# A change to a kernel

A Trainium2 kernel in raw Bass. Each change is traced through the code before it is run; then its result is given, and at the end why.

## The inputs

From the reference program:

~~~python
kernel_name = 'mk_gps_d1_gnn_r8_e2f42a'
~~~

The reference program's inputs, by name, type and shape:

~~~text
x: float32 [6250, 256]
src: int32 [200000]
dst: int32 [200000]
L0_gnn_W0: float32 [256, 256]
L0_gnn_b0: float32 [256]
L0_gnn_g0: float32 [256]
L0_gnn_beta0: float32 [256]
L0_gnn_W1: float32 [256, 256]
L0_gnn_b1: float32 [256]
L0_gnn_g1: float32 [256]
L0_gnn_beta1: float32 [256]
L0_mix_w_qkv: float32 [1536, 256]
L0_mix_w_out: float32 [256, 512]
L0_mix_b_out: float32 [256]
L0_ffn_Wr: float32 [256, 8]
L0_ffn_br: float32 [8]
L0_ffn_W1: float32 [8, 256, 512]
L0_ffn_b1: float32 [8, 512]
L0_ffn_W2: float32 [8, 512, 256]
L0_ffn_b2: float32 [8, 256]
L0_ffn_gamma: float32 [256]
L0_ffn_beta: float32 [256]
~~~

## The kernel

This version passes the check below. Parts that the changes do not touch are left out, as marked.

~~~python
from contextlib import ExitStack
import concourse.bass as bass
from concourse import mybir
F32 = mybir.dt.float32
F16 = mybir.dt.float16
I32 = mybir.dt.int32
I16 = mybir.dt.int16
U16 = mybir.dt.uint16
ALU = mybir.AluOpType
ACT = mybir.ActivationFunctionType
AX = mybir.AxisListType
P = 128
N = 6250
E = 200000
D = 256
DC = D // P
NT = 50
LAST = N // P
BLK = LAST + 1
NB = BLK + 1
EC = 1568
PAD_NODE = BLK * P
NCH = 1616
TW = 1632
GB = 8
SB = 16
SEGS = (64, 160, 576, 768)
SC = max(SEGS)
HB = NB // 2
NP = NT // 2
AW = D + 1
RW = 2 * D + 2
HEADS, DH = 8, 64
PAIRS = HEADS // 2
INNER = HEADS * DH
NE, F = 8, 512
FJ = 2 * F // P
EPS = 1e-5
X_SCALE = 2048.0
CAP = float(-(-N * 5 // (4 * NE)))
assert (E + (NB - 1) * (P - 1)) // P <= NCH and NCH % (2 * GB) == 0 and EC % (2 * SB) == 0
assert E <= P * EC and (E + (NB - 1) * (P - 1)) // P + -(-(P * EC - E) // P) <= TW
assert sum(SEGS) == EC and all(c % (2 * SB) == 0 for c in SEGS)
class Chain:
    def __init__(self, eng, sem):
        self.eng, self.sem, self.n, self.at = eng, sem, 0, 0
    def link(self, ins):
        ins.then_inc(self.sem, 1)
        self.n += 1
        self.eng.wait_ge(self.sem, self.at + self.n)
        if not isinstance(self.at, int):
            self.eng.nop(nofuse=True)
    def loop(self, count, links, body):
        first = self.n
        with self.eng.Fori(0, count) as i:
            self.at = i * links
            body(i)
            assert self.n - first == links, self.n - first
        self.at, self.n = 0, first + count * links
def pairs(eng, body):
    for p in range(2):
        body(p, p)
    with eng.Fori(1, (NP - 3) // 2) as i:
        for b in range(2):
            body(i * 2 + b, b)
    for p in range(NP - 3, NP):
        body(p, p % 2)
def gps_layer(nc, x, src, dst, w0, b0, g0, be0, w1, b1, g1, be1, wq, wkv, wo, bo,
              wr, br, fw1, fb1, fw2, fb2, ga, be, out):
    ctx = ExitStack()
    with ctx:
        def sb(name, shape, dt=F32):
            return ctx.enter_context(nc.sbuf_tensor(name, shape, dt))
        def sem(name):
            return ctx.enter_context(nc.semaphore(name))
        sorted_edges = nc.dram_tensor("sorted_edges", [P * TW, 1], I32, kind="Internal").ap()
        table = [nc.dram_tensor(f"table{n}", [NT * P, 2 * D], F16, kind="Internal").ap() for n in range(2)]
        xs = sb("xs", [P, NT * D])
        xn = sb("xn", [P, NT * D])
        agg = sb("agg", [P, NT * AW])
# ... lines 81 to 92 left out
        small = sb("small", [P, 320])
# ... lines 94 to 102 left out
        unscale_c = sb("unscale_c", [P, 2])
        fsc = sb("ffn_scales", [P, 8])
        aggi = agg[:, :].bitcast(I32)
        aggh = agg[:, :].bitcast(F16)
        e_src, e_dst = aggi[:, 0:EC], aggi[:, EC:2 * EC]
        e_pos, e_addr = agg[:, 2 * EC:3 * EC], aggi[:, 2 * EC:3 * EC]
        e_val = e_src
        e_blk = aggh[:, 6 * EC:7 * EC]
        e_mask = aggh[:, 7 * EC:8 * EC]
        e_scan = agg[:, 4 * EC:4 * EC + SC]
        m0 = 4 * EC + SC
        wkv_s = agg[:, m0:m0 + 2048]
        wq_s = agg[:, m0 + 2048:m0 + 3072]
        wo_s = agg[:, m0 + 3072:m0 + 4096]
        kv = agg[:, m0 + 4096:m0 + 5120]
        assert m0 + 5120 <= NT * AW
        ringf = ring[:, :, :, :].rearrange("p a b c -> p (a b c)").bitcast(F32)
        kv_sq = ringf[:, 0:1024]
        m_s = ringf[:, 1024:2048]
        dots_s = ringf[:, 2048:2560]
        zeros = ringf[:, 2560:3072]
        e_zero = ringf[:, 3072:3072 + SC // 2].bitcast(F16)
        e_sign = kv.bitcast(F16)[:, 0:EC]
        tri = ringf[:, 3456:3584]
        g_s = big[:, 0:512]
        gw = [big[:, 512:1024], big[:, 1024:1536]]
        gvec = [(big[:, 1536:1792], big[:, 1792:2048]), (big[:, 2048:2304], big[:, 2304:2560])]
        fw1_in, fw2_in = ringf[:, 0:2048], ringf[:, 2048:4096]
        w1p = big[:, 0:2048].bitcast(F16).rearrange("p (h c) -> p h c", h=2)
        w2p = big[:, 2048:4096].bitcast(F16).rearrange("p (h c) -> p h c", h=2)
        xfp = aggh.rearrange("p (t c) -> p t c", c=2 * AW)
        hid = [edst[:, n * 512:(n + 1) * 512].bitcast(F32) for n in range(2)]
        hp = ringf[:, 0:2048].bitcast(F16).rearrange("p (s h c) -> p s h c", s=4, h=2)
        fw_all = agg[:, 4 * EC + SC:4 * EC + SC + 4096]
        brow = [big[:, 2560:2816], big[:, 2816:3072]]
        b2two = xT[:, :, :].rearrange("p a b -> p (a b)")
        borow, b2row = big[0:1, 3072:3328], b2two[:, 0:D]
        stage = [big[:, 3328:3840], big[:, 0:512]]
        xTp = [xT[:, :, :].rearrange("p a b -> p (a b)"), ringf[:, 0:2 * D]]
        sel_f = sel[:, :, :, :].rearrange("p a b c -> p (a b c)").bitcast(F32)
        gab, beb = sel_f[:, 0:D], sel_f[:, D:2 * D]
        cnt = small[:, 0:NB]
        iota_b = small[:, 50:100]
        base = small[:, 100:150]
        nhalf = small[:, 150:200]
# ... lines 148 to 155 left out
        mean_s = ringf[:, 0:D]
        bank = [ctx.enter_context(nc.psum_tensor(f"bank{n}", [P, 512], F32)) for n in range(8)]
        def split(b):
            return sel[:, b, :, :].rearrange("p k c -> p (k c)").rearrange("p (t h d) -> p t h d", t=2, h=2)
        def two(ap):
            return ap.rearrange("p (t d) -> p t d", t=2)
        def both(ap):
            return ap.unsqueeze(1).to_broadcast([P, 2, D])
        def tile(buf, t, n=1):
            return buf[:, bass.ds(t * D, n * D)]
        s_edges, s_w, s_wmix, s_tabinit = sem("edges_in"), sem("weights_in"), sem("mix_weights_in"), sem("table_init")
        s_x = [sem(f"x_in{n}") for n in range(5)]
        s_const = sem("constants")
        s_pre = sem("pool_steps")
        s_cnt, s_tot, s_tot2, s_blkc, s_blkp = (sem("counts_ready"), sem("totals_ready"), sem("ends_column"),
                                                sem("chunk_compare"), sem("chunk_blocks"))
        s_endc, s_blkm = sem("block_ends"), sem("chunk_blocks_product")
        s_ci, s_sc = sem("chunk_iota"), sem("table_scales")
        s_rank = sem("segment_ranked")
        s_cin, s_sgn = sem("count_inputs"), sem("sign_sums")
        s_sidx = sem("scatter_indices")
        s_scat = [sem("scatter_even"), sem("scatter_odd")]
        s_back, s_tab = sem("sorted_back"), [[sem(f"table{l}_{p}_written") for p in ("even", "odd")] for l in range(2)]
        s_dve = sem("dve_chain")
        s_act = sem("act_chain")
        block = ctx.enter_context(nc.Block())
        s_sq1, s_rs1, s_nrm = sem("ln1_var"), sem("ln1_std"), sem("ln1_done")
        s_hi = [sem("table0_high"), sem("table1_high")]
        s_lo = [sem("table0_low"), sem("table1_low")]
        s_wc = sem("kv_weights_centred")
        s_mst, s_mtp, s_mxT, s_kvp, s_kvc, s_kvq, s_kvr, s_kvs, s_kn, s_dots = (
            sem("mix_staged"), sem("mix_transposed"), sem("mix_xT"), sem("kv_product"), sem("kv_copied"), sem("kv_squares"),
            sem("kv_var"), sem("kv_std"), sem("k_scaled"), sem("dots_added"))
        s_dd, s_mp, s_mc, s_gp, s_gc = (sem("dots_diag"), sem("m_product"), sem("m_copied"),
                                        sem("g_product"), sem("g_copied"))
        s_ost = sem("mixout_staged")
        s_otp, s_oxT, s_op, s_oa = sem("mixout_transposed"), sem("mixout_xT"), sem("mixout_product"), sem("mixout_added")
# ... lines 193 to 225 left out
        FN_GROUPS = LAST // 4
        assert LAST % 4 == 0
        @block.sync
        def _(sp):
            sp.dma_start(e_src, src).then_inc(s_edges, 16)
            sp.dma_start(e_dst, dst).then_inc(s_edges, 16)
            for n in range(5):
                w = NT // 5 * P
# ... lines 234 to 238 left out
            for l, (w, g, b, r) in enumerate(((w0, g0, be0, b0), (w1, g1, be1, b1))):
                sp.dma_start(gw[l].rearrange("p (c e) -> p c e", c=DC), w.rearrange("(c p) e -> p c e", p=P)).then_inc(s_w, 16)
                sp.dma_start(gvec[l][0], g.to_broadcast([P, D])).then_inc(s_w, 16)
                sp.dma_start(gvec[l][1], b.to_broadcast([P, D])).then_inc(s_w, 16)
                sp.dma_start(brow[l], r.to_broadcast([P, D])).then_inc(s_w, 16)
            sp.dma_start(borow, bo).then_inc(s_w, 16)
            sp.dma_start(wr_s[:, :].rearrange("p (c e) -> p c e", c=DC), wr.rearrange("(c p) e -> p c e", p=P)).then_inc(s_w, 16)
            sp.dma_start(br_s[:, :], br).then_inc(s_w, 16)
            def write_pair(l, p, b):
                sp.wait_ge(s_lo[l], p + 1)
                sp.dma_start(table[l][bass.ds(p * 2 * P, 2 * P), :].rearrange("(t p) c -> p t c", p=P),
                             sel[:, b, :, :].rearrange("p k c -> p (k c)").rearrange("p (t c) -> p t c", t=2)).then_inc(s_tab[l][b], 16)
            def write_table(l):
                with sp.Fori(0, NP // 2) as i:
                    for b in range(2):
                        write_pair(l, i * 2 + b, b)
                write_pair(l, NP - 1, 0)
            write_table(0)
            for n in range(4):
                if n == 0:
                    sp.wait_ge(s_oa, NP)
                else:
                    sp.wait_ge(s_wred, n)
# ... lines 262 to 271 left out
            for b in range(2):
                sp.wait_ge(s_scat[b], EC // 2 * 16)
            sp.dma_start(edst[:, :], sorted_edges.rearrange("(p c) o -> p (c o)", p=P)).then_inc(s_back, 16)
            write_table(1)
            sp.wait_ge(s_added[1], NCH + 4)
            sp.dma_start(gab, ga.to_broadcast([P, D])).then_inc(s_fvec, 16)
            sp.dma_start(beb, be.to_broadcast([P, D])).then_inc(s_fvec, 16)
            sp.wait_ge(s_pick, 1)
            _, chosen = nc.values_load_multi_w_load_instructions(small[0:1, 64:66].bitcast(I32), engines=(mybir.EngineType.SP,),
                                                                 min_val=0, max_val=NE - 1)
            for k, v in enumerate(chosen):
                sp.dma_start(fw1_in[:, k * 1024:(k + 1) * 1024].rearrange("p (c f) -> p c f", c=DC),
                             fw1[bass.ds(v, 1), :, :].rearrange("o (c p) f -> p (o c) f", p=P)).then_inc(s_fw1, 16)
                sp.dma_start(small[:, 80 + 4 * k:84 + 4 * k], fb1[bass.ds(v, 1), :, :].rearrange("o p c -> p (o c)")).then_inc(s_fw1, 16)
            for k, v in enumerate(chosen):
                sp.dma_start(fw2_in[:, k * 1024:(k + 1) * 1024].rearrange("p (c f) -> p c f", c=F // P),
                             fw2[bass.ds(v, 1), :, :].rearrange("o (c p) f -> p (o c) f", p=P)).then_inc(s_fw2, 16)
                sp.dma_start(b2two[:, k * D:(k + 1) * D], fb2[bass.ds(v, 1), :].to_broadcast([P, D])).then_inc(s_fw2, 16)
            with sp.Fori(0, FN_GROUPS) as g:
                sp.wait_ge(s_out, g + 1)
                sp.dma_start(out[bass.ds(g * 4 * P, 4 * P), :].rearrange("(t p) d -> p t d", p=P),
                             tile(xn, g * 4, 4).rearrange("p (t d) -> p t d", d=D)).then_inc(s_fdma, 16)
            sp.wait_ge(s_out, FN_GROUPS + 1)
            sp.dma_start(out[LAST * P:LAST * P + P, :], xn[:, LAST * D:LAST * D + D]).then_inc(s_fdma, 16)
            sp.wait_ge(s_fdma, 16 * (FN_GROUPS + 1))
        @block.gpsimd
        def _(pool):
            ch = Chain(pool, s_pre)
            pool.memset(small[:, :], 0.0).then_inc(s_const, 1)
            pool.wait_ge(s_const, 1)
            pool.iota(iota_b, [[1, NB]], base=0, channel_multiplier=0, allow_small_or_imprecise_dtypes=True).then_inc(s_const, 1)
            pool.memset(ones[:, :], 1.0).then_inc(s_const, 1)
            pool.iota(iota_p[:, :], [[1, P]], base=0, channel_multiplier=0, allow_small_or_imprecise_dtypes=True).then_inc(s_const, 1)
            ch.link(pool.memset(tri, 1.0))
            ch.link(pool.memset(ident[:, :], 0.0))
            ch.link(pool.memset(valid[:, :], 1.0))
            pool.affine_select(out=tri, in_=tri, compare_op=ALU.is_gt, fill=0.0, base=0,
                               pattern=[[1, P]], channel_multiplier=-1).then_inc(s_const, 1)
            pool.affine_select(out=ident[:, :], in_=ident[:, :], compare_op=ALU.not_equal, fill=1.0, base=0,
                               pattern=[[-1, P]], channel_multiplier=1).then_inc(s_const, 1)
            pool.affine_select(out=valid[:, :], in_=valid[:, :], compare_op=ALU.is_ge, fill=0.0, base=N - LAST * P - 1,
                               pattern=[[0, 1]], channel_multiplier=-1).then_inc(s_const, 1)
            pool.memset(eps_c[:, :], EPS).then_inc(s_const, 1)
            ch.link(pool.iota(edst[:, :], [[0, TW // 48], [1, 48]], base=0, channel_multiplier=48))
            ch.link(pool.tensor_scalar(edst[:, :], edst[:, :], 256.0, 128.0, op0=ALU.mult, op1=ALU.add))
            pool.dma_start(sorted_edges.rearrange("(p c) o -> p (c o)", p=P), edst[:, :]).then_inc(s_tabinit, 16)
            pool.iota(e_cmp, [[1, TW]], base=0, channel_multiplier=0, allow_small_or_imprecise_dtypes=True).then_inc(s_ci, 1)
            pool.wait_ge(s_tabinit, 16)
            def scatters(i, v):
                for b in range(2):
                    col = (i * 2 + b) * SB
                    if v:
                        pool.wait_ge(s_scat[b], i * (SB * 16))
                        pool.nop(nofuse=True)
                    pool.tensor_copy(idx_ring[:, b, :], e_addr[:, bass.ds(col, SB)]).then_inc(s_sidx, 1)
                    pool.tensor_copy(val_ring[:, b, :], e_val[:, bass.ds(col, SB)]).then_inc(s_sidx, 1)
                    pool.wait_ge(s_sidx, i * 4 + 2 * b + 2)
                    pool.nop(nofuse=True)
# ... lines 330 to 333 left out
            for n, cols in enumerate(SEGS):
                pool.wait_ge(s_rank, n + 1)
                if n == 0:
                    scatters(0, False)
# ... lines 338 to 342 left out
            for l in range(2):
                for b in range(2):
                    pool.wait_ge(s_tab[l][b], (NP + 1 - b) // 2 * 16)
                with pool.Fori(0, NCH // (2 * GB)) as i:
                    for b in range(2):
                        pool.wait_ge(s_gidx[l], i * 2 + b + 1)
                        pool.nop(nofuse=True)
                        for k in range(GB):
                            pool.indirect_dma_start(ring[:, b, k, 0:2 * D], None, table[l],
                                                    bass.IndirectOffsetOnAxis(ap=idx_ring[:, b, k:k + 1], axis=0)).then_inc(s_gath[l][b], 16)
                if l == 0:
                    pool.wait_ge(s_z[0], NP)
                    pool.memset(agg[:, :], 0.0).then_inc(s_zero, 1)
                with pool.Fori(0, NP) as p:
# ... lines 357 to 360 left out
            def xf_stage(p, b):
                pool.wait_ge(s_xf, p + 1)
                if not isinstance(p, int) or p >= 2:
                    pool.wait_ge(s_ft, p - 1)
                pool.nop(nofuse=True)
                pool.tensor_copy(stage[b], tile(xn, p * 2, 2)).then_inc(s_xc, 1)
            pairs(pool, xf_stage)
            pool.wait_ge(s_fvec, 32)
            with pool.Fori(0, NP) as p:
                pool.tensor_tensor(two(tile(xs, p * 2, 2)), two(tile(xs, p * 2, 2)), both(beb), op=ALU.add).then_inc(s_resb, 1)
            pool.wait_ge(s_xc, NP)
            pool.wait_ge(s_b2, 1)
            with pool.Fori(0, NP) as p:
                pool.tensor_tensor(two(tile(xn, p * 2, 2)), two(tile(xn, p * 2, 2)), both(b2row), op=ALU.add).then_inc(s_xfb, 1)
        @block.scalar
        def _(act):
            ch = Chain(act, s_act)
            act.wait_ge(s_const, 8)
            act.wait_ge(s_cin, 1)
            with act.Fori(0, (NB - HB) // 5) as i:
                for k in range(5):
                    b = i * 5 + k + HB
                    act.activation(e_sign, e_blk, ACT.Sign, bias=nhalf[:, bass.ds(b, 1)],
                                   accum_out=small[:, bass.ds(b + 200, 1)]).then_inc(s_act, 1)
                    act.wait_ge(s_act, i * 5 + k + 1)
                    act.nop(nofuse=True)
            act.sem_inc(s_sgn, 1)
            act.wait_ge(s_sq1, 1)
            act.activation(rstd[:, :], var_all, ACT.Sqrt, bias=eps_c[:, :]).then_inc(s_rs1, 1)
            def table_high(l, p, b):
                if not isinstance(p, int) or p >= 2:
                    act.wait_ge(s_tab[l][b], (p - b) * 8)
                    act.nop(nofuse=True)
                act.activation(split(b)[:, :, 0, :], two(tile(xn, p * 2, 2)), ACT.Copy,
                               scale=scale_c[:, l:l + 1]).then_inc(s_hi[l], 1)
            def first_high(p, b):
                act.wait_ge(s_nrm, p + 1)
                act.nop(nofuse=True)
                table_high(0, p, b)
            act.wait_ge(s_sc, 1)
            pairs(act, first_high)
            with act.Fori(0, NT) as t:
                act.activation(stage[0][:, 0:D], tile(xn, t), ACT.Copy).then_inc(s_mst, 1)
                act.wait_ge(s_mtp, t + 1)
                act.nop(nofuse=True)
# ... lines 406 to 408 left out
                act.activation(kv[:, 0:512], bank[0][:, :], ACT.Copy)
                act.activation(kv[:, 512:1024], bank[1][:, :], ACT.Copy).then_inc(s_kvc, 1)
                act.wait_ge(s_kvc, t + 1)
                act.nop(nofuse=True)
                act.activation(kv_sq, kv, ACT.Square).then_inc(s_kvq, 1)
                act.wait_ge(s_kvr, t + 1)
                act.nop(nofuse=True)
# ... lines 416 to 422 left out
            def mixout(p, b):
                act.activation(stage[0], tile(xn, p * 2, 2), ACT.Copy).then_inc(s_ost, 1)
                act.wait_ge(s_otp, p + 1)
                act.nop(nofuse=True)
                act.activation(xTp[b], bank[4 + b][:, :], ACT.Copy).then_inc(s_oxT, 1)
            pairs(act, mixout)
            for l in range(2):
                with act.Fori(0, NCH // (2 * GB)) as i:
                    for b in range(2):
                        act.wait_ge(s_chunk[l], (i * 2 + b + 1) * GB)
                        act.nop(nofuse=True)
                        act.activation(idx_ring[:, b, 0:GB], edst[:, bass.ds((i * 2 + b) * GB, GB)], ACT.Copy).then_inc(s_gidx[l], 1)
                def zT(p, b):
                    act.wait_ge(s_zt[l], p + 1)
                    if not isinstance(p, int) or p >= 2:
                        act.wait_ge(s_h[l], p - 1)
                    act.nop(nofuse=True)
                    act.activation(xTp[b], bank[4 + b][:, :], ACT.Copy).then_inc(s_zc[l], 1)
                pairs(act, zT)
                act.wait_ge(s_var[l], 1)
                act.activation(rstd[:, :], var_all, ACT.Sqrt, bias=eps_c[:, :]).then_inc(s_std[l], 1)
                def silu(p, b):
                    act.wait_ge(s_gb[l], p + 1)
                    act.nop(nofuse=True)
                    act.activation(tile(xn, p * 2, 2), tile(xn, p * 2, 2), ACT.Silu).then_inc(s_y[l], 1)
                    if l == 0:
                        act.wait_ge(s_y[0], p + 1)
                        act.nop(nofuse=True)
                        table_high(1, p, b)
                act.wait_ge(s_sc, 2)
                pairs(act, silu)
            act.wait_ge(s_var[2], 1)
            act.activation(rstd[:, :], var_all, ACT.Sqrt, bias=eps_c[:, :]).then_inc(s_std[2], 1)
            def xfT(p, b):
                act.wait_ge(s_ft, p + 1)
                act.nop(nofuse=True)
                act.activation(xfp[:, bass.ds(p * 2, 2), 0:D], two(bank[4 + b][:, :]), ACT.Copy, scale=X_SCALE).then_inc(s_fc, 1)
            pairs(act, xfT)
            for n in range(3):
# ... lines 462 to 471 left out
            def gelus(g, nt, before):
                w = nt * P
                for j in range(FJ):
# ... lines 475 to 479 left out
                    act.activation(hid[j % 2][:, 0:w], bank[4 + j % 4][:, 0:w], ACT.Gelu,
                                   bias=small[:, 80 + j:81 + j], scale=fsc[:, 3:4]).then_inc(s_gelu, 1)
                    act.wait_ge(s_gelu, n + 1)
                    if j == 3 and (not isinstance(g, int) or g > 0):
# ... lines 484 to 490 left out
            def std(g):
                act.wait_ge(s_fvar, g + 1)
                act.nop(nofuse=True)
                act.activation(small[:, 24:28], small[:, 20:24], ACT.Sqrt, bias=eps_c[:, :]).then_inc(s_fstd, 1)
            gelus(0, 4, False)
            with act.Fori(1, FN_GROUPS) as g:
# ... lines 497 to 500 left out
        def _(pe):
# ... lines 502 to 505 left out
            mm(bank[1][:, 0:NB], ones[:, :], cnt, start=True, stop=True)
            mm(bank[2][0:NB, 0:1], cnt, ones[:, 0:1], start=True, stop=True).then_inc(s_tot, 1)
            pe.wait_ge(s_tot2, 1)
            mm(bank[3][0:BLK, 0:1], tri[0:BLK, 0:BLK], small[0:BLK, 301:302], start=True, stop=False)
# ... lines 510 to 549 left out
            def transposes(stage_b, out_bank):
                for q in range(2 * DC):
                    m = pe.transpose(out_bank[:, q * P:(q + 1) * P], stage_b[:, q * P:(q + 1) * P], ident[:, :])
                return m
            def mixout(p, b):
                pe.wait_ge(s_ost, p + 1)
                transposes(stage[0], bank[4 + b]).then_inc(s_otp, 1)
                pe.wait_ge(s_oxT, p + 1)
                if not isinstance(p, int) or p >= 2:
                    pe.wait_ge(s_oa, p - 1)
                for q in range(2):
                    for c in range(DC):
                        mm(bank[b][:, q * D:(q + 1) * D], xTp[b][:, (q * DC + c) * P:(q * DC + c + 1) * P],
                           g_s[:, c * D:(c + 1) * D], start=c == 0, stop=False)
                    m = mm(bank[b][:, q * D:(q + 1) * D], ones[0:1, :], borow, start=False, stop=True)
                m.then_inc(s_op, 1)
            pairs(pe, mixout)
            pe.wait_ge(s_wred, 5)
            pe.wait_ge(s_oa, NP)
            for n in range(3):
                m = mm(bank[6][0:1, n * P:(n + 1) * P], small[:, 44 + n:45 + n], ident[:, :], start=True, stop=True)
# ... lines 571 to 573 left out
            for l in range(2):
# ... lines 575 to 577 left out
                if l == 0:
                    pe.wait_ge(s_oa, NP)
                with pe.Fori(0, NCH // (2 * GB)) as i:
                    for b in range(2):
# ... lines 582 to 589 left out
                def z_transposes(p, b):
                    pe.wait_ge(s_z[l], p + 1)
                    transposes(stage[b], bank[4 + b]).then_inc(s_zt[l], 1)
                def product(p, b):
                    if not isinstance(p, int) or p + 1 < NP:
                        z_transposes(p + 1, 1 - b)
                    pe.wait_ge(s_zc[l], p + 1)
                    if not isinstance(p, int) or p >= 2:
                        pe.wait_ge(s_hc[l], p - 1)
                    for q in range(2):
                        for c in range(DC):
                            m = mm(bank[6 + b][:, q * D:(q + 1) * D], xTp[b][:, (q * DC + c) * P:(q * DC + c + 1) * P],
                                   gw[l][:, c * D:(c + 1) * D], start=c == 0, stop=c == DC - 1)
                    m.then_inc(s_h[l], 1)
# ... lines 604 to 623 left out
            PARTS = ((0, 0), (0, 1), (1, 0))
            pe.wait_ge(s_w1l, 2)
            pe.wait_ge(s_fl, NP)
            def ups(g, j, nt):
                k, jj = j // 4, j % 4
                n = g * FJ + j
                if not isinstance(g, int) or n >= 4:
                    pe.wait_ge(s_gelu, n - 3)
                for c in range(DC):
                    w = k * 1024 + c * 512 + jj * P
                    for a, b in PARTS:
                        m = mm(bank[4 + j % 4][:, 0:nt * P], w1p[:, a, w:w + P],
                               xfp[:, bass.ds(g * 4, nt), b * D + c * P:b * D + (c + 1) * P],
                               start=c == a == b == 0, stop=c == DC - 1 and a == 1)
                m.then_inc(s_up, 1)
# ... lines 639 to 652 left out
            def experts(g, nt, after):
                for j in range(FJ):
                    if j + 2 < FJ:
                        ups(g, j + 2, nt)
                    elif after:
                        ups(g + 1, j + 2 - FJ, after)
                    downs(g, j, nt)
            ups(0, 0, 4)
            ups(0, 1, 4)
            experts(0, 4, 4)
            with pe.Fori(1, FN_GROUPS - 1) as g:
                experts(g, 4, 4)
            experts(FN_GROUPS - 1, 4, 1)
            experts(FN_GROUPS, 1, 0)
        @block.vector
        def _(dve):
            ch = Chain(dve, s_dve)
            link = ch.link
            dve.wait_ge(s_const, 8)
            dve.wait_ge(s_edges, 32)
            link(dve.tensor_scalar(e_addr, e_src, 7, None, op0=ALU.arith_shift_right))
            link(dve.tensor_copy(e_blk, e_addr))
            link(dve.tensor_scalar(e_src, e_src, P - 1, None, op0=ALU.bitwise_and))
            link(dve.scalar_tensor_tensor(e_val, e_dst, 256.0, e_src, op0=ALU.mult, op1=ALU.add))
            link(dve.memset(e_zero, 0.0))
            link(dve.tensor_scalar(nhalf, iota_b, -1.0, 0.5, op0=ALU.mult, op1=ALU.add))
            dve.sem_inc(s_cin, 1)
            def count(i):
                for k in range(5):
                    b = i * 5 + k
                    link(dve.tensor_scalar(e_mask, e_blk, iota_b[:, bass.ds(b, 1)], 0.0, op0=ALU.is_equal, op1=ALU.add,
                                           accum_out=cnt[:, bass.ds(b, 1)]))
            ch.loop(HB // 5, 5, count)
            link(dve.memset(small[:, NB + 200:NB + 201], -float(EC)))
            dve.wait_ge(s_sgn, 1)
            link(dve.tensor_tensor(cnt[:, HB:NB], small[:, HB + 200:NB + 200], small[:, HB + 201:NB + 201], op=ALU.subtract))
            dve.tensor_scalar(cnt[:, HB:NB], cnt[:, HB:NB], 0.5, None, op0=ALU.mult).then_inc(s_cnt, 1)
            dve.wait_ge(s_tot, 1)
            link(dve.tensor_scalar(tmpi, bank[1][:, 0:NB], float(P - 1), None, op0=ALU.add))
            link(dve.tensor_scalar(tmpi, tmpi, 7, None, op0=ALU.arith_shift_right))
            link(dve.tensor_copy(tmp, tmpi))
            link(dve.tensor_tensor_scan(cend, tmp, e_zero[:, 0:NB], 0.0, op0=ALU.add, op1=ALU.add))
            link(dve.tensor_sub(tmp, cend, tmp))
            link(dve.scalar_tensor_tensor(base, tmp, float(P), bank[0][:, 0:NB], op0=ALU.mult, op1=ALU.add))
            link(dve.tensor_scalar(base, base, -1.0, None, op0=ALU.add))
            link(dve.tensor_scalar(tmpi[0:NB, 0:1], bank[2][0:NB, 0:1], float(P - 1), None, op0=ALU.add))
            link(dve.tensor_scalar(tmpi[0:NB, 0:1], tmpi[0:NB, 0:1], 7, None, op0=ALU.arith_shift_right))
            dve.tensor_copy(small[0:NB, 301:302], tmpi[0:NB, 0:1]).then_inc(s_tot2, 1)
            for n, width in enumerate(SEGS):
                cols = slice(sum(SEGS[:n]), sum(SEGS[:n + 1]))
                scan = e_scan[:, 0:width]
                mask = e_mask[:, 0:width]
                def rank(i):
                    for k in range(5):
                        b = i * 5 + k
                        link(dve.tensor_scalar(mask, e_blk[:, cols], iota_b[:, bass.ds(b, 1)], None, op0=ALU.is_equal))
                        link(dve.tensor_tensor_scan(scan, mask, e_zero[:, 0:width], base[:, bass.ds(b, 1)], op0=ALU.add, op1=ALU.add))
                        dve.tensor_copy(base[:, bass.ds(b, 1)], scan[:, width - 1:width])
                        link(dve.copy_predicated(e_pos[:, cols], mask.bitcast(U16), scan))
                ch.loop(NB // 5, 15, rank)
                ip = e_addr[:, cols]
                link(dve.tensor_copy(ip, e_pos[:, cols]))
                link(dve.tensor_scalar(scan.bitcast(I32), ip, 7, None, op0=ALU.arith_shift_right))
                link(dve.tensor_scalar(ip, ip, P - 1, None, op0=ALU.bitwise_and))
                dve.scalar_tensor_tensor(ip, ip, float(TW), scan.bitcast(I32), op0=ALU.mult, op1=ALU.add).then_inc(s_rank, 1)
                dve.wait_ge(s_rank, n + 1)
            dve.wait_ge(s_endc, 1)
            link(dve.tensor_copy(small[0:BLK, 302:303], bank[3][0:BLK, 0:1]))
            dve.wait_ge(s_ci, 1)
            dve.tensor_scalar(e_cmp, e_cmp, small[0:BLK, 302:303], None, op0=ALU.is_ge).then_inc(s_blkc, 1)
            dve.wait_ge(s_blkm, 1)
            for n in range(4):
                w = TW // 4
                ins = dve.tensor_copy(blk_row[0:1, n * w:(n + 1) * w], bank[n][0:1, 0:w])
            ins.then_inc(s_blkp, 1)
            def stat_tile(buf, t):
                return dve.bn_stats(stats[:, bass.ds(t * 6, 6)], tile(buf, t))
            def variances(ready):
                sv = stats[:, :].rearrange("p (t c) -> p t c", c=6)
                link(dve.tensor_tensor(mean_all, sv[:, :, 1], sv[:, :, 4], op=ALU.add))
                link(dve.tensor_scalar(mean_all, mean_all, 0.5, None, op0=ALU.mult))
                link(dve.tensor_tensor(nmr[:, :], sv[:, :, 1], sv[:, :, 4], op=ALU.subtract))
                link(dve.tensor_tensor(nmr[:, :], nmr[:, :], nmr[:, :], op=ALU.mult))
                link(dve.tensor_tensor(var_all, sv[:, :, 2], sv[:, :, 5], op=ALU.add))
                link(dve.tensor_scalar(nmr[:, :], nmr[:, :], 0.25, None, op0=ALU.mult))
                dve.scalar_tensor_tensor(var_all, var_all, 1.0 / D, nmr[:, :], op0=ALU.mult, op1=ALU.add).then_inc(ready, 1)
            def finish_stats(std, value, signal=True):
                dve.wait_ge(std, value)
                link(dve.reciprocal(rstd[:, :], rstd[:, :]))
                ins = dve.scalar_tensor_tensor(nmr[:, :], mean_all, -1.0, rstd[:, :], op0=ALU.mult, op1=ALU.mult)
                if signal:
                    ins.then_inc(s_nmr, 1)
                else:
                    link(ins)
# ... lines 747 to 754 left out
            def table_low(l, p, b):
                dve.wait_ge(s_hi[l], p + 1)
                dve.nop(nofuse=True)
                dve.scalar_tensor_tensor(split(b)[:, :, 1, :], two(tile(xn, p * 2, 2)), scale_c[:, l:l + 1],
                                         split(b)[:, :, 0, :], op0=ALU.mult, op1=ALU.subtract).then_inc(s_lo[l], 1)
            def norm_pair(p):
                for q in range(2):
                    t = p * 2 + q
                    ins = dve.tensor_scalar(tile(xn, t), tile(xs, t), rstd[:, bass.ds(t, 1)], nmr[:, bass.ds(t, 1)],
                                            op0=ALU.mult, op1=ALU.add)
                return ins
            def first(p, b):
                if isinstance(p, int) and p == 0:
                    norm_pair(0).then_inc(s_nrm, 1)
                if not isinstance(p, int) or p + 1 < NP:
                    norm_pair(p + 1).then_inc(s_nrm, 1)
                table_low(0, p, b)
# ... lines 772 to 775 left out
            link(dve.tensor_scalar(small[:, 0:32], small[:, 0:32], -1.0 / DH, None, op0=ALU.mult))
            dve.tensor_tensor(wg, wg, small[:, 0:32].unsqueeze(2).to_broadcast([P, 32, DH]), op=ALU.add).then_inc(s_wc, 1)
            dve.memset(zeros, 0.0).then_inc(s_wc, 1)
            link(dve.memset(dots_s, 0.0))
            def kv_tile(t):
                dve.wait_ge(s_kvq, t + 1)
                dve.nop(nofuse=True)
                link(dve.tensor_reduce(small[:, 0:16], kv_sq.rearrange("p (g e) -> p g e", e=DH), axis=AX.X, op=ALU.add))
                link(dve.tensor_scalar(small[:, 0:16], small[:, 0:16], 1.0 / DH, EPS, op0=ALU.mult, op1=ALU.add))
                dve.tensor_tensor(small[:, 16:24], small[:, 0:8], small[:, 8:16], op=ALU.mult).then_inc(s_kvr, 1)
                dve.wait_ge(s_kvs, t + 1)
                dve.nop(nofuse=True)
                link(dve.reciprocal(small[:, 32:40], small[:, 24:32]))
                kg = kv[:, 0:512].rearrange("p (g e) -> p g e", e=DH)
                dve.tensor_tensor(kg, kg, small[:, 32:40].unsqueeze(2).to_broadcast([P, 8, DH]), op=ALU.mult).then_inc(s_kn, 1)
            ch.loop(NT, 3, kv_tile)
            dve.wait_ge(s_dots, NT + 1)
            for h in range(2):
# ... lines 794 to 796 left out
                if h == 0:
                    link(ins)
            ins.then_inc(s_dd, 1)
            with dve.Fori(0, NP // 2) as i:
                for b in range(2):
# ... lines 802 to 804 left out
                    dve.tensor_tensor(tile(xs, p * 2, 2), tile(xs, p * 2, 2), bank[b][:, :], op=ALU.add).then_inc(s_oa, 1)
            dve.wait_ge(s_op, NP)
            dve.tensor_tensor(tile(xs, NT - 2, 2), tile(xs, NT - 2, 2), bank[0][:, :], op=ALU.add).then_inc(s_oa, 1)
            dve.wait_ge(s_w, 16 * 11)
# ... lines 809 to 824 left out
            for n in range(4):
                dve.wait_ge(s_wmax, 16 * (n + 1))
                dve.tensor_reduce(small[:, 304 + n:305 + n], fw_all, axis=AX.X, op=ALU.max, apply_absolute_value=True).then_inc(s_wred, 1)
            dve.wait_ge(s_wmax, 16 * 5)
            link(dve.tensor_reduce(small[:, 46:47], fw_all[:, 0:NE * F // P], axis=AX.X, op=ALU.max, apply_absolute_value=True))
# ... lines 830 to 851 left out
            for l in range(2):
                def selectors(i, b):
                    dve.wait_ge(s_chunk[l], (i * 2 + b + 1) * GB)
                    dve.nop(nofuse=True)
                    dve.tensor_tensor(sel[:, b, :, :], iota_p[:, :].unsqueeze(1).to_broadcast([P, GB, P]),
                                      esrc[:, bass.ds((i * 2 + b) * GB, GB)].unsqueeze(2).to_broadcast([P, GB, P]),
                                      op=ALU.is_equal).then_inc(s_sel[l][b], 1)
                for b in range(2):
                    dve.wait_ge(s_tab[l][b], (NP + 1 - b) // 2 * 16)
                for b in range(2):
                    selectors(0, b)
# ... lines 863 to 876 left out
                            part = agg[:, bass.ds(where[k] * AW, AW)]
                            dve.tensor_tensor(part, part, bank[k % 4][:, 0:AW], op=ALU.add).then_inc(s_added[l], 1)
                        selectors(i + 1, b)
                dve.wait_ge(s_added[l], NCH + 4)
                u = small[:, 0:NT]
                link(dve.tensor_scalar(u, aggv[:, :, D], 1.0, None, op0=ALU.max))
                link(dve.reciprocal(u, u))
                link(dve.tensor_scalar(u, u, unscale_c[:, l:l + 1], None, op0=ALU.mult))
                def z_pair(p, b):
                    if not isinstance(p, int) or p >= 2:
                        dve.wait_ge(s_zt[l], p - 1)
                        dve.nop(nofuse=True)
                    for q in range(2):
                        t = p * 2 + q
                        ins = dve.scalar_tensor_tensor(stage[b][:, q * D:(q + 1) * D], agg[:, bass.ds(t * AW, D)],
                                                       small[:, bass.ds(t, 1)], tile(xn, t), op0=ALU.mult, op1=ALU.add)
                    ins.then_inc(s_z[l], 1)
                def h_pair(p, b):
                    dve.wait_ge(s_h[l], p + 1)
                    dve.nop(nofuse=True)
                    dve.tensor_tensor(two(tile(xn, p * 2, 2)), two(bank[6 + b][:, :]), both(brow[l]), op=ALU.add).then_inc(s_hc[l], 1)
                    if not isinstance(p, int) or p + 2 < NP:
                        z_pair(p + 2, b)
                    dve.wait_ge(s_hc[l], p + 1)
                    dve.nop(nofuse=True)
                    for q in range(2):
                        stat_tile(xn, p * 2 + q).then_inc(s_st[l], 1)
                z_pair(0, 0)
                z_pair(1, 1)
                pairs(dve, h_pair)
                dve.wait_ge(s_st[l], NT)
                variances(s_var[l])
                finish_stats(s_std[l], 1, False)
                if l == 0:
                    link(dve.memset(ring[:, :, :, 2 * D:2 * D + 1], 1.0))
                def scaled(p):
                    for q in range(2):
                        t = p * 2 + q
                        ins = dve.scalar_tensor_tensor(tile(xn, t), tile(xn, t), rstd[:, bass.ds(t, 1)], gvec[l][0],
                                                       op0=ALU.mult, op1=ALU.mult)
                    ins.then_inc(s_nr[l], 1)
                def emit(p, b):
                    if not isinstance(p, int) or p + 2 < NP:
# ... lines 920 to 922 left out
                    else:
                        dve.wait_ge(s_y[1], p + 1)
                        dve.nop(nofuse=True)
                        dve.tensor_tensor(tile(xs, p * 2, 2), tile(xs, p * 2, 2), tile(xn, p * 2, 2), op=ALU.add).then_inc(s_res, 1)
                        dve.wait_ge(s_res, p + 1)
                        dve.nop(nofuse=True)
# ... lines 929 to 936 left out
            def xfT_low(p, b):
                if not isinstance(p, int) or p + 2 < NP:
                    norm_pair(p + 2).then_inc(s_xf, 1)
                dve.wait_ge(s_fc, p + 1)
                dve.nop(nofuse=True)
                dve.scalar_tensor_tensor(xfp[:, bass.ds(p * 2, 2), D:2 * D], two(bank[4 + b][:, :]), X_SCALE,
                                         xfp[:, bass.ds(p * 2, 2), 0:D], op0=ALU.mult, op1=ALU.subtract).then_inc(s_fl, 1)
            norm_pair(0).then_inc(s_xf, 1)
            norm_pair(1).then_inc(s_xf, 1)
            pairs(dve, xfT_low)
            dve.wait_ge(s_mean, 1)
            for c in range(DC):
                ins = dve.tensor_scalar(mean_s[:, c * P:(c + 1) * P], ones[:, :], bank[c][:, 0:1], 1.0 / N, op0=ALU.mult, op1=ALU.mult)
            ins.then_inc(s_mb, 1)
            w8, e8, c8, o8, p8 = (small[:, 8 * n:8 * n + 8] for n in (0, 1, 2, 3, 4))
            one = small[:, 60:61]
            def softmax(src_ap, dst_ap, n):
                link(dve.tensor_reduce(one, src_ap, axis=AX.X, op=ALU.max))
                dve.tensor_scalar(w8, src_ap, one, None, op0=ALU.subtract).then_inc(s_exin, 1)
                dve.wait_ge(s_ex, n)
                dve.nop(nofuse=True)
                link(dve.tensor_reduce(one, e8, axis=AX.X, op=ALU.add))
                link(dve.reciprocal(one, one))
                link(dve.tensor_scalar(dst_ap, e8, one, None, op0=ALU.mult))
# ... lines 961 to 991 left out
            for k in range(2):
                cols = slice(k * 1024, (k + 1) * 1024)
                dve.tensor_scalar(fw2_in[:, cols], fw2_in[:, cols], tw[k], fsc[:, 1:2], op0=ALU.mult, op1=ALU.mult).then_inc(s_w2t, 1)
            for k in range(2):
                cols = slice(k * 1024, (k + 1) * 1024)
                dve.wait_ge(s_w2h, k + 1)
                dve.tensor_tensor(w2p[:, 1, cols], fw2_in[:, cols], w2p[:, 0, cols], op=ALU.subtract).then_inc(s_w2l, 1)
            link(dve.tensor_scalar(b2two[:, D:2 * D], b2two[:, D:2 * D], tw[1], None, op0=ALU.mult))
            dve.scalar_tensor_tensor(b2row, b2row, tw[0], b2two[:, D:2 * D], op0=ALU.mult, op1=ALU.add).then_inc(s_b2, 1)
            def add_outputs(g, nt):
                dve.wait_ge(s_xfb, g * 2 + min(nt, 2))
                for q in range(nt):
                    t = g * 4 + q
                    dve.wait_ge(s_outp, t + 1)
                    dve.nop(nofuse=True)
                    dve.scalar_tensor_tensor(tile(xn, t), bank[q][:, 0:D], fsc[:, 4:5], tile(xn, t),
                                             op0=ALU.mult, op1=ALU.add).then_inc(s_fo, 1)
            def out_stats(g, nt):
                dve.wait_ge(s_fo, g * 4 + nt)
                dve.nop(nofuse=True)
                for q in range(nt):
                    ins = dve.bn_stats(stats[:, q * 6:q * 6 + 6], tile(xn, g * 4 + q))
                link(ins)
                for q in range(nt):
                    ins = dve.bn_aggr(mv[:, q * 2:q * 2 + 2], stats[:, q * 6:q * 6 + 6])
                link(ins)
                dve.tensor_copy(small[:, 20:20 + nt], mv[:, 0:2 * nt].rearrange("p (q c) -> p q c", c=2)[:, :, 1]).then_inc(s_fvar, 1)
            def out_norm(g, nt):
# ... lines 1020 to 1027 left out
                for q in range(nt):
                    t = g * 4 + q
                    ins = dve.scalar_tensor_tensor(tile(xn, t), tile(xn, t), small[:, 28 + q:29 + q], tile(xs, t),
                                                   op0=ALU.mult, op1=ALU.add)
                ins.then_inc(s_out, 1)
            def lows(g, nt, before):
                w = nt * P
                for j in range(FJ):
# ... lines 1036 to 1043 left out
                    if before and j == 5:
                        out_norm(g - 1, 4)
            dve.wait_ge(s_resb, NP)
            lows(0, 4, False)
            ch.loop(FN_GROUPS - 1, 3, lambda i: lows(i + 1, 4, True))
# ... lines 1049 to 1052 left out
def kernel(**inputs):
# ... lines 1054 to 1065 left out
    def row(name):
        return a[name].reshape(1, -1)
# ... lines 1068 to 1078 left out
    args = {n: nc.dram_tensor(f"in_{n}", v.shape, mybir.dt.from_np(v.dtype), kind="ExternalInput").ap() for n, v in arrays.items()}
    out = nc.dram_tensor("out", (NT * P, D), F32, kind="ExternalOutput").ap()
# ... lines 1081 to 1084 left out
~~~

## The check

Each version is built for the chip and then run in the instruction-level simulator with its race detector on. The run must end, and the outputs must be finite and agree with the reference within bounds. A version can fail by a data race, a semaphore race, a deadlock, NaN or inf, wrong values, a read of memory that it has not written, or a refusal by the build. The simulator fills memory that was never written with NaN and refuses most reads of bytes that still belong to an earlier tile.

## Change 1, to the kernel above

~~~diff
--- before.py
+++ after.py
@@ -24,9 +24,10 @@
 TW = 1632
 GB = 8
 SB = 16
-SEGS = (64, 160, 576, 768)
+ES, EW = 3, 64
+SEGS = (EW,) * ES + (608, 768)
 SC = max(SEGS)
-HB = NB // 2
+HB = 35
 NP = NT // 2
 AW = D + 1
 RW = 2 * D + 2
@@ -118,11 +119,17 @@
         assert m0 + 5120 <= NT * AW
         ringf = ring[:, :, :, :].rearrange("p a b c -> p (a b c)").bitcast(F32)
         kv_sq = ringf[:, 0:1024]
+        r_mask = xn[:, 0:NB * (EW + 1)].rearrange("p (b w) -> p b w", b=NB)
+        r_scan = xn[:, NB * (EW + 1):2 * NB * (EW + 1)].rearrange("p (b w) -> p b w", b=NB)
+        r_pos = xn[:, 2 * NB * (EW + 1):2 * NB * (EW + 1) + NB * EW].rearrange("p (b w) -> p b w", b=NB)
+        r0 = 2 * NB * (EW + 1) + NB * EW
+        r_keep = xn[:, r0:r0 + NB * (EW + 1) // 2].bitcast(F16)
         m_s = ringf[:, 1024:2048]
         dots_s = ringf[:, 2048:2560]
         zeros = ringf[:, 2560:3072]
         e_zero = ringf[:, 3072:3072 + SC // 2].bitcast(F16)
-        e_sign = kv.bitcast(F16)[:, 0:EC]
+        c_mask = [xn[:, k * EC // 2:(k + 1) * EC // 2].bitcast(F16) for k in range(5)]
+        c_sign = [xn[:, (k + 5) * EC // 2:(k + 6) * EC // 2].bitcast(F16) for k in range(5)]
         tri = ringf[:, 3456:3584]
         g_s = big[:, 0:512]
         gw = [big[:, 512:1024], big[:, 1024:1536]]
@@ -171,7 +178,7 @@
                                                 sem("chunk_compare"), sem("chunk_blocks"))
         s_endc, s_blkm = sem("block_ends"), sem("chunk_blocks_product")
         s_ci, s_sc = sem("chunk_iota"), sem("table_scales")
-        s_rank = sem("segment_ranked")
+        s_rank, s_keep = sem("segment_ranked"), sem("block_starts")
         s_cin, s_sgn = sem("count_inputs"), sem("sign_sums")
         s_sidx = sem("scatter_indices")
         s_scat = [sem("scatter_even"), sem("scatter_odd")]
@@ -305,6 +312,8 @@
             ch.link(pool.memset(tri, 1.0))
             ch.link(pool.memset(ident[:, :], 0.0))
             ch.link(pool.memset(valid[:, :], 1.0))
+            ch.link(pool.memset(r_keep, 1.0))
+            pool.memset(r_keep.rearrange("p (b w) -> p b w", b=NB)[:, :, 0], 0.0).then_inc(s_keep, 1)
             pool.affine_select(out=tri, in_=tri, compare_op=ALU.is_gt, fill=0.0, base=0,
                                pattern=[[1, P]], channel_multiplier=-1).then_inc(s_const, 1)
             pool.affine_select(out=ident[:, :], in_=ident[:, :], compare_op=ALU.not_equal, fill=1.0, base=0,
@@ -377,14 +386,16 @@
             ch = Chain(act, s_act)
             act.wait_ge(s_const, 8)
             act.wait_ge(s_cin, 1)
-            with act.Fori(0, (NB - HB) // 5) as i:
+            def signs(i):
                 for k in range(5):
                     b = i * 5 + k + HB
-                    act.activation(e_sign, e_blk, ACT.Sign, bias=nhalf[:, bass.ds(b, 1)],
-                                   accum_out=small[:, bass.ds(b + 200, 1)]).then_inc(s_act, 1)
-                    act.wait_ge(s_act, i * 5 + k + 1)
-                    act.nop(nofuse=True)
-            act.sem_inc(s_sgn, 1)
+                    act.activation(c_sign[k], e_blk, ACT.Sign, bias=nhalf[:, bass.ds(b, 1)],
+                                   accum_out=small[:, bass.ds(b + 200, 1)]).then_inc(s_sgn, 1)
+            signs(0)
+            with act.Fori(1, (NB - HB) // 5) as i:
+                act.wait_ge(s_sgn, i * 5)
+                act.nop(nofuse=True)
+                signs(i)
             act.wait_ge(s_sq1, 1)
             act.activation(rstd[:, :], var_all, ACT.Sqrt, bias=eps_c[:, :]).then_inc(s_rs1, 1)
             def table_high(l, p, b):
@@ -672,21 +683,22 @@
             dve.wait_ge(s_edges, 32)
             link(dve.tensor_scalar(e_addr, e_src, 7, None, op0=ALU.arith_shift_right))
             link(dve.tensor_copy(e_blk, e_addr))
-            link(dve.tensor_scalar(e_src, e_src, P - 1, None, op0=ALU.bitwise_and))
-            link(dve.scalar_tensor_tensor(e_val, e_dst, 256.0, e_src, op0=ALU.mult, op1=ALU.add))
-            link(dve.memset(e_zero, 0.0))
             link(dve.tensor_scalar(nhalf, iota_b, -1.0, 0.5, op0=ALU.mult, op1=ALU.add))
             dve.sem_inc(s_cin, 1)
             def count(i):
                 for k in range(5):
                     b = i * 5 + k
-                    link(dve.tensor_scalar(e_mask, e_blk, iota_b[:, bass.ds(b, 1)], 0.0, op0=ALU.is_equal, op1=ALU.add,
-                                           accum_out=cnt[:, bass.ds(b, 1)]))
-            ch.loop(HB // 5, 5, count)
+                    ins = dve.tensor_scalar(c_mask[k], e_blk, iota_b[:, bass.ds(b, 1)], 0.0, op0=ALU.is_equal, op1=ALU.add,
+                                            accum_out=cnt[:, bass.ds(b, 1)])
+                link(ins)
+            ch.loop(HB // 5, 1, count)
             link(dve.memset(small[:, NB + 200:NB + 201], -float(EC)))
-            dve.wait_ge(s_sgn, 1)
+            dve.wait_ge(s_sgn, NB - HB)
             link(dve.tensor_tensor(cnt[:, HB:NB], small[:, HB + 200:NB + 200], small[:, HB + 201:NB + 201], op=ALU.subtract))
             dve.tensor_scalar(cnt[:, HB:NB], cnt[:, HB:NB], 0.5, None, op0=ALU.mult).then_inc(s_cnt, 1)
+            link(dve.tensor_scalar(e_src, e_src, P - 1, None, op0=ALU.bitwise_and))
+            link(dve.scalar_tensor_tensor(e_val, e_dst, 256.0, e_src, op0=ALU.mult, op1=ALU.add))
+            link(dve.memset(e_zero, 0.0))
             dve.wait_ge(s_tot, 1)
             link(dve.tensor_scalar(tmpi, bank[1][:, 0:NB], float(P - 1), None, op0=ALU.add))
             link(dve.tensor_scalar(tmpi, tmpi, 7, None, op0=ALU.arith_shift_right))
@@ -694,11 +706,30 @@
             link(dve.tensor_tensor_scan(cend, tmp, e_zero[:, 0:NB], 0.0, op0=ALU.add, op1=ALU.add))
             link(dve.tensor_sub(tmp, cend, tmp))
             link(dve.scalar_tensor_tensor(base, tmp, float(P), bank[0][:, 0:NB], op0=ALU.mult, op1=ALU.add))
-            link(dve.tensor_scalar(base, base, -1.0, None, op0=ALU.add))
+            link(dve.tensor_scalar(r_mask[:, :, 0], base, -1.0, None, op0=ALU.add))
             link(dve.tensor_scalar(tmpi[0:NB, 0:1], bank[2][0:NB, 0:1], float(P - 1), None, op0=ALU.add))
             link(dve.tensor_scalar(tmpi[0:NB, 0:1], tmpi[0:NB, 0:1], 7, None, op0=ALU.arith_shift_right))
             dve.tensor_copy(small[0:NB, 301:302], tmpi[0:NB, 0:1]).then_inc(s_tot2, 1)
-            for n, width in enumerate(SEGS):
+            def addresses(ip, scan):
+                link(dve.tensor_scalar(scan.bitcast(I32), ip, 7, None, op0=ALU.arith_shift_right))
+                link(dve.tensor_scalar(ip, ip, P - 1, None, op0=ALU.bitwise_and))
+                return dve.scalar_tensor_tensor(ip, ip, float(TW), scan.bitcast(I32), op0=ALU.mult, op1=ALU.add)
+            dve.wait_ge(s_keep, 1)
+            def rank_all(n):
+                link(dve.tensor_tensor(r_mask[:, :, 1:], e_blk[:, bass.ds(n * EW, EW)].unsqueeze(1).to_broadcast([P, NB, EW]),
+                                       iota_b.unsqueeze(2).to_broadcast([P, NB, EW]), op=ALU.is_equal))
+                link(dve.tensor_tensor_scan(r_scan.rearrange("p b w -> p (b w)"), r_keep, r_mask.rearrange("p b w -> p (b w)"),
+                                            0.0, op0=ALU.mult, op1=ALU.add))
+                dve.tensor_copy(r_mask[:, :, 0], r_scan[:, :, EW])
+                link(dve.tensor_tensor(r_pos, r_scan[:, :, 1:], r_mask[:, :, 1:], op=ALU.mult))
+                ip = e_addr[:, bass.ds(n * EW, EW)]
+                pos = e_pos[:, bass.ds(n * EW, EW)]
+                link(dve.tensor_reduce(pos, r_pos.rearrange("p b w -> p w b"), axis=AX.X, op=ALU.add))
+                link(dve.tensor_copy(ip, pos))
+                addresses(ip, e_scan[:, 0:EW]).then_inc(s_rank, 1)
+            ch.loop(ES, 7, rank_all)
+            link(dve.tensor_copy(base, r_mask[:, :, 0]))
+            for n, width in list(enumerate(SEGS))[ES:]:
                 cols = slice(sum(SEGS[:n]), sum(SEGS[:n + 1]))
                 scan = e_scan[:, 0:width]
                 mask = e_mask[:, 0:width]
@@ -710,11 +741,8 @@
                         dve.tensor_copy(base[:, bass.ds(b, 1)], scan[:, width - 1:width])
                         link(dve.copy_predicated(e_pos[:, cols], mask.bitcast(U16), scan))
                 ch.loop(NB // 5, 15, rank)
-                ip = e_addr[:, cols]
-                link(dve.tensor_copy(ip, e_pos[:, cols]))
-                link(dve.tensor_scalar(scan.bitcast(I32), ip, 7, None, op0=ALU.arith_shift_right))
-                link(dve.tensor_scalar(ip, ip, P - 1, None, op0=ALU.bitwise_and))
-                dve.scalar_tensor_tensor(ip, ip, float(TW), scan.bitcast(I32), op0=ALU.mult, op1=ALU.add).then_inc(s_rank, 1)
+                link(dve.tensor_copy(e_addr[:, cols], e_pos[:, cols]))
+                addresses(e_addr[:, cols], scan).then_inc(s_rank, 1)
                 dve.wait_ge(s_rank, n + 1)
             dve.wait_ge(s_endc, 1)
             link(dve.tensor_copy(small[0:BLK, 302:303], bank[3][0:BLK, 0:1]))
@@ -892,11 +920,11 @@
                                                        small[:, bass.ds(t, 1)], tile(xn, t), op0=ALU.mult, op1=ALU.add)
                     ins.then_inc(s_z[l], 1)
                 def h_pair(p, b):
+                    if not isinstance(p, int) or p + 2 < NP:
+                        z_pair(p + 2, b)
                     dve.wait_ge(s_h[l], p + 1)
                     dve.nop(nofuse=True)
                     dve.tensor_tensor(two(tile(xn, p * 2, 2)), two(bank[6 + b][:, :]), both(brow[l]), op=ALU.add).then_inc(s_hc[l], 1)
-                    if not isinstance(p, int) or p + 2 < NP:
-                        z_pair(p + 2, b)
                     dve.wait_ge(s_hc[l], p + 1)
                     dve.nop(nofuse=True)
                     for q in range(2):
~~~

### Trace

1. Hunks in order.
- Constants: SEGS becomes (64, 64, 64, 608, 768); HB goes from 25 to 35.
- Views: r_mask, r_scan, r_pos, r_keep, c_mask and c_sign are laid over xn; e_sign is removed.
- Semaphores: s_keep is added.
- Pool: two memsets of r_keep.
- ACT: sign sums write c_sign[k]; s_sgn is counted per activation instead of raised once.
- DVE counts: c_mask[k], one link per five; the e_src, e_val and e_zero writes move below s_cnt; the wait on s_sgn is 15.
- DVE ranks: base-1 goes to r_mask column 0; rank_all runs three trips; the last two segments keep the old loop.
- h_pair: z_pair(p + 2, b) moves above the s_h wait.

2. Constants. NB = 50, EC = 1568. 3*64 + 608 + 768 = 1568; 608 = 19*32 and 64 = 2*32, so the asserts hold. SC stays 768, so e_scan, m0 and e_zero do not move. HB//5 = 7 and (NB-HB)//5 = 3, both exact.

3. Space in xn (12800 fp32 columns). r_mask 0..3250, r_scan 3250..6500, r_pos 6500..9700, r_keep 9700..11325 (1625 words = 3250 fp16 = 50*65). c_mask 0..3920, c_sign 3920..7840. All are inside xn, and r_keep touches neither c_mask nor c_sign.

4. Can ACT still be writing c_sign when DVE writes r_scan or r_pos? ACT issues 5 + 2*5 = 15 activations, each raising s_sgn by 1. DVE runs `dve.wait_ge(s_sgn, NB - HB)`, which is 15, before any r_ write. Only ACT increments this semaphore, so 15 is met only by the last one. Closed.

5. ACT trips: signs(0) covers b = 35..39; i=1 waits for 5 and covers 40..44; i=2 waits for 10 and covers 45..49. c_sign[k] is rewritten only after the previous trip's five increments. Within a trip the five outputs are distinct, and the accumulators go to small columns 235..249. ScalarE's queue is strict FIFO. Inputs e_blk and nhalf are both linked before `dve.sem_inc(s_cin, 1)`. The moved bitwise_and touches only e_src, which ACT does not read.

6. Count values. The subtraction takes small[235:250] minus small[236:251]; column 250 is memset to -EC and linked. Sum of Sign(blk - b + 0.5) differs by twice the count between b and b+1; times 0.5 gives the count. Columns 0..34 come from DVE, trips i = 0..6, b up to 34. The fifth instruction of each trip is linked, and DVE executes in order, so the earlier four are finished when that wait passes; c_mask[k] is then reused. No overlap is left open.

7. r_keep. `ch.link(pool.memset(r_keep, 1.0))` completes before the strided memset of column 0, which raises s_keep. DVE waits s_keep >= 1 before the scan. The s_const increments are untouched, so the waits for 8 still mean the same. A Pool memset in SBUF is legal.

8. Moved writes: e_val reads e_src after the mask, linked; e_zero is linked before the scan that builds cend. Pool reads e_val only after s_rank >= 1, which comes later in DVE order. Nothing printed reads them between the old and new places.

9. rank_all, trip n=0. r_mask column 0 = base-1, linked. Columns 1..64 get e_blk[0:64] == iota_b, linked, so all 3250 elements are written before the scan. The scan is state = keep*state + mask: at each block's column 0 keep is 0, so state = base-1; afterwards it adds the matches. Thus scan[b, j] = base-1 + inclusive count, as the old scan with its initial value gave. Are 0*state and the flattening safe? State is finite (about 208,000, below 2^24), and r_mask is contiguous in (b w).

10. `dve.tensor_copy(r_mask[:, :, 0], r_scan[:, :, EW])` is unlinked. Its source was linked; the next instruction reads r_mask[:, :, 1:] and r_scan[:, :, 1:], different elements from those it writes. Its result is next read by the scan of trip n+1, after several later links on the same in-order engine. The Trainium skill warns about same-engine read-after-write with no wait between; here later completed links stand between.

11. r_pos = scan*mask; the reduce over b picks the single matching block, since e_blk takes 0..49. The result lands in e_pos[n*64 : n*64+64]; the copy makes it int32 in the same bytes, as the old code does with these views. Links: equality, scan, product, reduce, copy, two in addresses = 7, equal to `ch.loop(ES, 7, rank_all)`.

12. The last stt in addresses is unlinked, and the per-segment s_rank wait is gone for these three. e_scan[0:64] is rewritten only after five links of the next trip, all issued behind that stt on DVE. After the third trip `link(dve.tensor_copy(base, r_mask[:, :, 0]))` sits between it and the next write of e_scan. base then holds base-1+192 columns' counts, what the old loop needs. `list(enumerate(SEGS))[ES:]` gives n = 3, 4, with cols 192..800 and 800..1568; waits are 4 and 5, matching the increments.

13. Pool consumes segments by `pool.wait_ge(s_rank, n + 1)` for n = 0..4, five increments, all from DVE in order. It reads finished columns while DVE writes later ones. The scatter inner lines are partly left out; the counts per segment divide by 32.

14. When is xn next used? norm_pair on DVE writes it after all ranking; first_high on ACT waits s_nrm. The printed DMAs do not target xn early. Where e_cmp, blk_row and tmp live is in left-out lines, so whether one aliases xn cannot be told; e_cmp is written by Pool during this phase.

15. h_pair. z_pair(p+2) waits s_zt >= p+1, the transposes of pair p, so stage[b] is free. Can this hang? At p=0: z_pair(2) needs transposes(0), which need s_z >= 1, given by z_pair(0). At a middle p=10: transposes(10) run in product(9), before its matmuls, and need s_z >= 11, from z_pair(10) in h_pair(8); product(9) needs s_hc >= 8, from h_pair(7). At p = 23 and 24 no z_pair is issued. No cycle. Reads of xn tiles of pair p+2 precede h_pair(p+2)'s overwrite, and h_pair(p) writes another pair.

16. The wait counts on s_z, s_zt and s_hc are unchanged in total, so the Pool wait for s_z[0] >= NP still closes with 25.

17. Weighing: every printed path closes. The riskiest new access is r_scan/r_pos over c_sign, closed by `dve.wait_ge(s_sgn, NB - HB)`; next is the use of xn beside aliases that are left out, which would give a data race if one lay there. The forecast is that it passes.

Verdict before the run: it passes the check (chance of passing: 73 in 100).

### Result

The version passed the check.

## Why change 1 passed

A near version failed with a data race:

~~~text
RaceCondition: Single-core race (core 0)
WRITE(agg) without proper synchronization with prior op WRITE(agg) which is DVE instruction #4, but this WRITE is only synchronized with DVE instructions through #3.
Prior Instruction I-3543 : DVE TensorScalarPtr out=[dt.float16@agg_set+10976:[[25700, 128], [1, 1568]], dt.float32@small_set:R[DVE_tmp_3541][[320, 128], [1, 1]]] in=[dt.float16@agg_set+9408:[[25700, 128], [1, 1568]], dt.float32@small_set:R[DVE_tmp_3548][[320, 128], [1, 1]], 0] op0=AluOpType.is_equal reverse0=False op1=AluOpType.add reverse1=False apply_transpose=False is_tensor_scalar_addr=False is_scalar_tensor_tensor=False is_tensor_tensor_scan=False negate_second_output=False 
[cut]
~~~

From that version to this one:

~~~diff
--- before.py
+++ after.py
@@ -129,5 +129,6 @@
         zeros = ringf[:, 2560:3072]
         e_zero = ringf[:, 3072:3072 + SC // 2].bitcast(F16)
-        e_sign = kv.bitcast(F16)[:, 0:EC]
+        c_mask = [xn[:, k * EC // 2:(k + 1) * EC // 2].bitcast(F16) for k in range(5)]
+        c_sign = [xn[:, (k + 5) * EC // 2:(k + 6) * EC // 2].bitcast(F16) for k in range(5)]
         tri = ringf[:, 3456:3584]
         g_s = big[:, 0:512]
@@ -386,9 +387,14 @@
             act.wait_ge(s_const, 8)
             act.wait_ge(s_cin, 1)
-            with act.Fori(0, (NB - HB) // 5) as i:
+            def signs(i):
                 for k in range(5):
                     b = i * 5 + k + HB
-                    act.activation(e_sign, e_blk, ACT.Sign, bias=nhalf[:, bass.ds(b, 1)],
+                    act.activation(c_sign[k], e_blk, ACT.Sign, bias=nhalf[:, bass.ds(b, 1)],
                                    accum_out=small[:, bass.ds(b + 200, 1)]).then_inc(s_sgn, 1)
+            signs(0)
+            with act.Fori(1, (NB - HB) // 5) as i:
+                act.wait_ge(s_sgn, i * 5)
+                act.nop(nofuse=True)
+                signs(i)
             act.wait_ge(s_sq1, 1)
             act.activation(rstd[:, :], var_all, ACT.Sqrt, bias=eps_c[:, :]).then_inc(s_rs1, 1)
@@ -683,5 +689,5 @@
                 for k in range(5):
                     b = i * 5 + k
-                    ins = dve.tensor_scalar(e_mask, e_blk, iota_b[:, bass.ds(b, 1)], 0.0, op0=ALU.is_equal, op1=ALU.add,
+                    ins = dve.tensor_scalar(c_mask[k], e_blk, iota_b[:, bass.ds(b, 1)], 0.0, op0=ALU.is_equal, op1=ALU.add,
                                             accum_out=cnt[:, bass.ds(b, 1)])
                 link(ins)
~~~

The place most easily broken is the count loop, which now links only every fifth instruction. In the near version five `dve.tensor_scalar(e_mask, ...)` in a row wrote the same `e_mask` with one link at the end. The message names this: a WRITE(agg) after the prior WRITE(agg) by DVE instruction #4, synchronized only through #3, and the prior instruction is an `is_equal` TensorScalarPtr with a [1, 1568] fp16 output in agg. The second write is likely the next count.

Here `c_mask[k]` gives each of the five its own 784-word range of xn (0 to 3920), and the `link(ins)` ending a trip stands before the next trip reuses a range. The rule, from the message: two DVE writes to the same bytes need a wait or an explicit drain between them, even though both are on one engine.

`c_sign[k]` does the same on ACT: the near version wrote one `e_sign` with no wait, while this one runs `act.wait_ge(s_sgn, i * 5)` before each reuse. The message does not name that pair; it is likely a second race there, not run to a report. In the older passing kernel each count was linked and each sign followed by a wait on `s_act`.

On a chip. No chip run of this version is shown, and a pass in the simulator leaves that open.

The trace in hindsight. The forecast was right. Step 5 decided it for ACT: distinct outputs within a trip, a wait between trips. Step 6 gave the wait between trips for DVE but did not say that the five outputs are distinct.

The figure of about 208,000 in step 9 holds as a rough upper figure: the real edges fill at most (E + 49*127)/128, that is 1611 chunks of 128 slots, and the 704 padding edges come after them, so the state stays below about 207,000. 

Step 6 leaned on in-order execution for the four unlinked counts; distinct ranges are what the near version's message shows to matter. Step 13 and step 14 rested on left-out lines (`scatters`, `e_cmp`); the pass settles for the simulator that nothing there collides with xn.

To carry over. When per-instruction waits on one engine are thinned to one per group, check that every output in the group has its own bytes and that a wait stands before the next group reuses them.
